# Loading and quantising the feed-forward weights in three parts, and the order of the down-projection matmuls with their waits

A Trainium2 kernel in raw Bass, reviewed for correctness before it was run.

## The reference

~~~python
import numpy as np
import jax
import jax.numpy as jnp
def _softmax(x, axis=-1):
    return jax.nn.softmax(x, axis=axis)
def _gelu(x):
    return jax.nn.gelu(x, approximate=True)
def _silu(x):
    return jax.nn.silu(x)
def _sigmoid(x):
    return jax.nn.sigmoid(x)
def _layernorm(x, axis=-1, eps=1e-05):
    m = jnp.mean(x, axis=axis, keepdims=True)
    v = jnp.var(x, axis=axis, keepdims=True)
    return (x - m) / jnp.sqrt(v + eps)
def _scatter_add(tgt, idx, src, axis=0):
    return tgt.at[idx].add(src)
def _segment_sum(src, seg, n):
    return jax.ops.segment_sum(src, seg, n)
kernel_name = 'mk_decoder_postln_d1_seqx_r4_d3a475'
def setup_inputs(seed: int=0):
    np.random.seed(seed)
    _w = jnp.asarray
    def _rec_inputs():
        import jax
        import jax.numpy as jnp
        _rk = jax.random.key(seed)
        x = -0.0002928 + 1 * jax.random.normal(jax.random.fold_in(_rk, 1), (128, 128, 256), jnp.float32)
        _lenS = 128 - jax.random.randint(jax.random.fold_in(_rk, 7), (128,), 0, max(1, 128 // 4) + 1, jnp.int32)
        _lenS2 = 128 - jax.random.randint(jax.random.fold_in(_rk, 8), (128,), 0, max(1, 128 // 4) + 1, jnp.int32)
        _ctx_1024P = jax.random.normal(jax.random.fold_in(_rk, 11), (128, 16, 256), jnp.float32)
        _ctx_1024c = jax.random.dirichlet(jax.random.fold_in(_rk, 511), 0.3 * jnp.ones((16,), jnp.float32), (128, 128))
        _ctx_1024t = jnp.einsum('bsk,bkd->bsd', _ctx_1024c, _ctx_1024P)
        _ctx_1024t = _ctx_1024t * jax.lax.rsqrt(jnp.mean(jnp.square(_ctx_1024t)) + 1e-12) * 0.953939
        ctx_1024 = 4.13588e-05 + 0.999923 * (_ctx_1024t + 0.3 * jax.random.normal(jax.random.fold_in(_rk, 611), (128, 128, 256), jnp.float32))
        return (x, ctx_1024)
    x, ctx_1024 = _rec_inputs()
    def _L0_attn_setup():
        import jax, jax.numpy as jnp
        import numpy as np
        MODEL_DIM = 256
        HEADS = 16
        HEAD_DIM = MODEL_DIM // HEADS
        B, T = (2, 512)
        TB_LEN = 125
        key = jax.random.key(seed)
        ks = jax.random.split(key, 12)
        s = 0.02
        d = MODEL_DIM
        return {'x': jax.random.normal(ks[0], (B, T, d), dtype=jnp.float32), 'Wq': jax.random.normal(ks[1], (d, d), dtype=jnp.float32) * s, 'bq': jnp.zeros((d,), jnp.float32), 'Wk': jax.random.normal(ks[2], (d, d), dtype=jnp.float32) * s, 'bk': jnp.zeros((d,), jnp.float32), 'Wv': jax.random.normal(ks[3], (d, d), dtype=jnp.float32) * s, 'bv': jnp.zeros((d,), jnp.float32), 'Wo': jax.random.normal(ks[4], (d, d), dtype=jnp.float32) * s, 'bo': jnp.zeros((d,), jnp.float32), 'et_gate': jax.random.normal(ks[5], (1, 1, 1), dtype=jnp.float32), 'is_gate': jax.random.normal(ks[6], (1, 1, 1), dtype=jnp.float32), 'time_bias': jnp.linspace(-1.0, 1.0, TB_LEN, dtype=jnp.float32).reshape(1, 1, TB_LEN)}
    _L0_attn_all = _L0_attn_setup()
    _L0_attn_in = {k: v for k, v in _L0_attn_all.items() if k in ('Wq', 'bq', 'Wk', 'bk', 'Wv', 'bv', 'Wo', 'bo', 'et_gate', 'is_gate', 'time_bias')}
    del _L0_attn_all
    def _L0_xattn_setup():
        import jax, jax.numpy as jnp
        import numpy as np
        HIDDEN = 256
        NUM_HEADS = 16
        HEAD_DIM = HIDDEN // NUM_HEADS
        key = jax.random.key(seed)
        k1, k2, k3, k4, k5, k6 = jax.random.split(key, 6)
        B, SQ, SKV = (4, 256, 512)
        s = HIDDEN ** (-0.5)
        return {'xq': jax.random.normal(k1, (B, SQ, HIDDEN), jnp.float32), 'xkv': jax.random.normal(k2, (B, SKV, HIDDEN), jnp.float32), 'Wq': jax.random.normal(k3, (HIDDEN, HIDDEN), jnp.float32) * s, 'Wkv': jax.random.normal(k4, (2 * HIDDEN, HIDDEN), jnp.float32) * s, 'Wout': jax.random.normal(k5, (HIDDEN, HIDDEN), jnp.float32) * s, 'bout': jax.random.normal(k6, (HIDDEN,), jnp.float32) * 0.01}
    _L0_xattn_all = _L0_xattn_setup()
    _L0_xattn_in = {k: v for k, v in _L0_xattn_all.items() if k in ('Wq', 'Wkv', 'Wout', 'bout')}
    del _L0_xattn_all
    def _L0_ffn_setup():
        import jax, jax.numpy as jnp
        import numpy as np
        BLOCK = 16
        _GRID = jnp.array([0.0, 0.5, 1.0, 1.5, 2.0, 3.0, 4.0, 6.0], dtype=jnp.float32)
        _MID = jnp.array([0.25, 0.75, 1.25, 1.75, 2.5, 3.5, 5.0], dtype=jnp.float32)
        def fp4_quant_dequant(x):
            shape = x.shape
            xb = x.reshape(shape[:-1] + (shape[-1] // BLOCK, BLOCK))
            scale = jnp.max(jnp.abs(xb), axis=-1, keepdims=True) / 6.0
            scale = jnp.maximum(scale, jnp.float32(1e-12))
            xn = xb / scale
            idx = jnp.searchsorted(_MID, jnp.abs(xn))
            q = _GRID[idx] * jnp.sign(xn) * scale
            return q.reshape(shape)
        def fp4_linear(x, w):
            xq = fp4_quant_dequant(x)
            wq = fp4_quant_dequant(w)
            return jnp.einsum('bsk,nk->bsn', xq, wq)
        key = jax.random.key(seed)
        k1, k2, k3, k4 = jax.random.split(key, 4)
        H, I = (256, 704)
        x = jax.random.normal(k1, (4, 1024, H), dtype=jnp.float32)
        w_gate = jax.random.normal(k2, (I, H), dtype=jnp.float32) * 0.02
        w_up = jax.random.normal(k3, (I, H), dtype=jnp.float32) * 0.02
        w_down = jax.random.normal(k4, (H, I), dtype=jnp.float32) * 0.02
        return {'x': x, 'w_gate': w_gate, 'w_up': w_up, 'w_down': w_down}
    _L0_ffn_all = _L0_ffn_setup()
    _L0_ffn_in = {k: v for k, v in _L0_ffn_all.items() if k in ('w_gate', 'w_up', 'w_down')}
    del _L0_ffn_all
    return {'x': x, 'ctx_1024': ctx_1024, 'L0_attn_Wq': _L0_attn_in['Wq'], 'L0_attn_bq': _L0_attn_in['bq'], 'L0_attn_Wk': _L0_attn_in['Wk'], 'L0_attn_bk': _L0_attn_in['bk'], 'L0_attn_Wv': _L0_attn_in['Wv'], 'L0_attn_bv': _L0_attn_in['bv'], 'L0_attn_Wo': _L0_attn_in['Wo'], 'L0_attn_bo': _L0_attn_in['bo'], 'L0_attn_et_gate': _L0_attn_in['et_gate'], 'L0_attn_is_gate': _L0_attn_in['is_gate'], 'L0_attn_time_bias': _L0_attn_in['time_bias'], 'L0_xattn_Wq': _L0_xattn_in['Wq'], 'L0_xattn_Wkv': _L0_xattn_in['Wkv'], 'L0_xattn_Wout': _L0_xattn_in['Wout'], 'L0_xattn_bout': _L0_xattn_in['bout'], 'L0_ffn_w_gate': _L0_ffn_in['w_gate'], 'L0_ffn_w_up': _L0_ffn_in['w_up'], 'L0_ffn_w_down': _L0_ffn_in['w_down']}
def reference(x, ctx_1024, L0_attn_Wq, L0_attn_bq, L0_attn_Wk, L0_attn_bk, L0_attn_Wv, L0_attn_bv, L0_attn_Wo, L0_attn_bo, L0_attn_et_gate, L0_attn_is_gate, L0_attn_time_bias, L0_xattn_Wq, L0_xattn_Wkv, L0_xattn_Wout, L0_xattn_bout, L0_ffn_w_gate, L0_ffn_w_up, L0_ffn_w_down):
    import jax
    import jax.numpy as jnp
    def _L0_attn_ref(x, Wq, bq, Wk, bk, Wv, bv, Wo, bo, et_gate, is_gate, time_bias):
        import jax, jax.numpy as jnp
        import numpy as np
        MODEL_DIM = 256
        HEADS = 16
        HEAD_DIM = MODEL_DIM // HEADS
        B, T = (2, 512)
        TB_LEN = 125
        Bb, Tt, D = x.shape
        H, hd = (HEADS, HEAD_DIM)
        Q = (x @ Wq.T + bq).reshape(Bb, Tt, H, hd).transpose(0, 2, 1, 3)
        K = (x @ Wk.T + bk).reshape(Bb, Tt, H, hd).transpose(0, 2, 1, 3)
        V = (x @ Wv.T + bv).reshape(Bb, Tt, H, hd).transpose(0, 2, 1, 3)
        scores = jnp.einsum('bhqd,bhkd->bhqk', Q, K) / jnp.sqrt(jnp.float32(hd))
        pos = jnp.arange(Tt)[None, :] - jnp.arange(Tt)[:, None]
        idx = jnp.clip(pos + TB_LEN // 2, 0, TB_LEN - 1)
        tp = time_bias[:, :, idx]
        tp = jnp.squeeze(tp, axis=1)[None, None]
        scores = scores + jax.nn.sigmoid(et_gate) * tp + is_gate
        attn = jax.nn.softmax(scores, axis=-1)
        context = jnp.matmul(attn, V)
        context = context.transpose(0, 2, 1, 3, 4).reshape(Bb, Tt, D)
        return context @ Wo.T + bo
    def _L0_xattn_ref(xq, xkv, Wq, Wkv, Wout, bout):
        import jax, jax.numpy as jnp
        import numpy as np
        HIDDEN = 256
        NUM_HEADS = 16
        HEAD_DIM = HIDDEN // NUM_HEADS
        B, SQ, H = xq.shape
        SKV = xkv.shape[1]
        scale = HEAD_DIM ** (-0.5)
        q = (xq @ Wq.T).reshape(B, SQ, NUM_HEADS, HEAD_DIM)
        kv = (xkv @ Wkv.T).reshape(B, SKV, 2, NUM_HEADS, HEAD_DIM)
        k, v = (kv[:, :, 0], kv[:, :, 1])
        att = jax.nn.softmax(jnp.einsum('bxhd,byhd->bhxy', q, k) * scale, axis=-1)
        x = jnp.einsum('bhxy,byhd->bxhd', att, v).reshape(B, SQ, H)
        return x @ Wout.T + bout
    def _L0_ffn_ref(x, w_gate, w_up, w_down):
        import jax, jax.numpy as jnp
        import numpy as np
        BLOCK = 16
        _GRID = jnp.array([0.0, 0.5, 1.0, 1.5, 2.0, 3.0, 4.0, 6.0], dtype=jnp.float32)
        _MID = jnp.array([0.25, 0.75, 1.25, 1.75, 2.5, 3.5, 5.0], dtype=jnp.float32)
        def fp4_quant_dequant(x):
            shape = x.shape
            xb = x.reshape(shape[:-1] + (shape[-1] // BLOCK, BLOCK))
            scale = jnp.max(jnp.abs(xb), axis=-1, keepdims=True) / 6.0
            scale = jnp.maximum(scale, jnp.float32(1e-12))
            xn = xb / scale
            idx = jnp.searchsorted(_MID, jnp.abs(xn))
            q = _GRID[idx] * jnp.sign(xn) * scale
            return q.reshape(shape)
        def fp4_linear(x, w):
            xq = fp4_quant_dequant(x)
            wq = fp4_quant_dequant(w)
            return jnp.einsum('bsk,nk->bsn', xq, wq)
        gate = fp4_linear(x, w_gate)
        y = fp4_linear(x, w_up)
        h = jax.nn.silu(gate) * y
        return fp4_linear(h, w_down)
    x = _layernorm(x + _L0_attn_ref(x, L0_attn_Wq, L0_attn_bq, L0_attn_Wk, L0_attn_bk, L0_attn_Wv, L0_attn_bv, L0_attn_Wo, L0_attn_bo, L0_attn_et_gate, L0_attn_is_gate, L0_attn_time_bias), axis=-1)
    x = _layernorm(x + _L0_xattn_ref(x, ctx_1024, L0_xattn_Wq, L0_xattn_Wkv, L0_xattn_Wout, L0_xattn_bout), axis=-1)
    x = _layernorm(x + _L0_ffn_ref(x, L0_ffn_w_gate, L0_ffn_w_up, L0_ffn_w_down), axis=-1)
    return x
_drawn_inputs = setup_inputs
def setup_inputs(seed=0):
    import zlib
    import numpy as np
    out = dict(_drawn_inputs(seed))
    spreads = {'L0_attn_bq': (0.0, 0.8),
     'L0_attn_bk': (0.0, 0.8),
     'L0_attn_bv': (0.0, 0.289),
     'L0_attn_bo': (0.0, 0.1)}
    factors = {'L0_attn_Wq': 8.0,
     'L0_attn_Wk': 8.0,
     'L0_attn_Wv': 6.286,
     'L0_attn_time_bias': 8.0,
     'L0_xattn_bout': 5.937}
    for name, (base, spread) in spreads.items():
        noise = np.random.default_rng([zlib.crc32(name.encode()), seed]).standard_normal(out[name].shape)
        drawn = base * np.exp(spread * noise) if base else spread * noise
        out[name] = jnp.asarray(drawn.astype(out[name].dtype))
    for name, factor in factors.items():
        out[name] = (out[name] * factor).astype(out[name].dtype)
    return out
~~~

## The kernel before

This version passed the check below.

Parts that the change does not touch are left out, as marked.

~~~python
from contextlib import ExitStack
import concourse.bass as bass
from concourse import mybir
ALU = mybir.AluOpType
ACT = mybir.ActivationFunctionType
AX_X = mybir.AxisListType.X
F32 = mybir.dt.float32
F16 = mybir.dt.float16
BF16 = mybir.dt.bfloat16
U32 = mybir.dt.uint32
P = 128
D = 256
KC = D // P
H = 16
HD = D // H
ROWS = 32
GROUPS = P // ROWS
PER_BANK = H // GROUPS
I = 704
IP = 768
IC = IP // P
HALF = I // 2
BLK = 16
LEAD = 3
LAG = H + 1
SCALE = HD ** -0.5
EPS = 1e-5
TINY = 1e-12
NUDGE = 1.0 + 2.0 ** -22
EXPONENT = 0x7F800000
W_SCALE = 16.0
F_SCALE = 64.0
H_BITS = 6
PARTS = ((0, 0), (0, 1), (1, 0))
ROUND_HALF = 1.5 * 2.0 ** 22
SEMS = (
    "weights_in gates_in init_done sig_tanh wq_done wt_filled wt_high wt_split w_high w_split bias_done "
    "xt_in xt_high_a xt_split_a ctx_out qk_a k_a kq_low_a v_ps_a v_a max_ps_a0 max_ps_a1 max_a0 max_a1 seed_a0 seed_a1 mt_ps_a mt_a score_a0 score_a1 exp_a0 exp_a1 "
    "pv_a ct_a tok_a rden_a ctxn_a "
    "x_in att_in mem_in mem_high mem_split y_out cn_ps_o cn_o wo_o res_o xb_o x1 x1_split "
    "xt_ps_b xt_b qk_b k_b kq_low_b v_ps_b v_b max_ps_b0 max_ps_b1 max_b0 max_b1 mt_ps_b mt_b score_b0 score_b1 exp_b0 exp_b1 "
    "pv_b ct_b tok_b rden_b ctxn_b cn_ps_n cn_n wo_n res_n xb_n x2 x2_kept "
    "xq_c xt_ps_c xt_c gate0 up0 gate1 up1 tanh0 tanh1 h0 h1 rnd0 rnd1 hf0 hf1 hh0 hh1 hq0 hq1 xq_high xq_split x1_high "
    "ht_ps0 ht_ps1 ht0 ht1 down_c res_f y "
    "half_stat_o half_stat_n half_stat_f stat_o stat_n stat_f var_o var_n var_f rstd_o rstd_n rstd_f dve_step_r pool_step_r"
).split()
def build(nc, xt, x, ctxt, w_self, w_cross, w_ffn, cols, rows_bc, tbias, consts, negsel, out):
    n_a = xt.shape[0] - 1
    n_r = x.shape[0]
    groups = n_a // H
    assert H == 16 and n_a == groups * H
    ctx_dram = nc.dram_tensor("ctx_dram", (H, n_a * P * HD), F32, kind="Internal").ap()
    es = ExitStack()
    with es:
        def sb(name, shape, dt=F32):
            return es.enter_context(nc.sbuf_tensor(name, shape, dt))
        s = {n: es.enter_context(nc.semaphore(n)) for n in SEMS}
        scores = es.enter_context(nc.psum_tensor("scores", [P, GROUPS, 512], F32))
        work = es.enter_context(nc.psum_tensor("work", [P, 4, 512], F32))
        wself = sb("wself", [P, 4, KC, D])
        wcross = sb("wcross", [P, 4, KC, D])
        wraw = sb("wraw", [P, 3 * IP * KC])
        wnorm = sb("wnorm", [P, 3 * IP * KC])
        wmagic = sb("wmagic", [P, 3 * IP * KC])
        wamax = sb("wamax", [P, 3 * IP * KC // BLK])
        wscale = sb("wscale", [P, 3 * IP * KC // BLK])
        wrecip = sb("wrecip", [P, 3 * IP * KC // BLK])
        wself16 = sb("wself16", [P, 2, 3, KC, D], F16)
        wcross16 = sb("wcross16", [P, 2, 3, KC, D], F16)
        wgu = sb("wgu", [P, 2, KC, 2 * I], F16)
        wdn = sb("wdn", [P, 2, IC, D], F16)
        ident = sb("ident", [P, P])
        ident16 = sb("ident16", [P, P], F16)
# ... lines 74 to 86 left out
        sig = sb("sig", [P, 2])
        bias_qk = sb("bias_qk", [P, PER_BANK, P], F16)
        bias_kq = sb("bias_kq", [P, P])
        neg_half = sb("neg_half", [P, 1])
# ... lines 91 to 129 left out
        xm_c = sb("xm_c", [P, D])
        xs_c = sb("xs_c", [P, 4, D // BLK])
        xq = sb("xq", [P, D])
        xq16 = sb("xq16", [P, 2, D], F16)
# ... lines 134 to 137 left out
        hm = sb("hm", [P, 2, HALF])
        hs = sb("hs", [P, 2, 4, HALF // BLK])
        hq = sb("hq", [P, 2, HALF])
        hq16 = sb("hq16", [P, 2, IP], F16)
        hqt16 = sb("hqt16", [P, 2, IC, P], F16)
        y_sb = sb("y_sb", [P, D])
        def flat(t):
            return t[:, :, :].rearrange("p c n -> p (c n)")
        def blocks(ap):
            return ap.rearrange("p (n e) -> p n e", e=BLK)
        def spread(ap, n):
            return ap.unsqueeze(2).broadcast_to([P, n, BLK])
        def steps(eng, step):
            def numbers(i):
                return eng.snap(i), eng.snap(i + 1)
            step((0, 1), None, True, True)
            with eng.Fori(1, LAG) as i:
                step(numbers(i), None, False, True)
            step((LAG, LAG + 1), (0, 1), False, True)
            with eng.Fori(LAG + 1, n_a) as i:
                step(numbers(i), numbers(i - LAG), False, False)
            with eng.Fori(n_a - LAG, n_r) as r:
                step(None, numbers(r), False, False)
        def over(first, eng, old):
            def last(name):
                if not first:
                    eng.wait_ge(s[name], old)
            return last
        def ffn_weight(part, f):
            if f < 4:
                return wgu[:, part, f % 2, (f // 2) * I:(f // 2 + 1) * I], I
            return wdn[:, part, 3 * (f - 4):3 * (f - 3), :].rearrange("p c n -> p (c n)"), IP
        fills = [scores[:, 0:2, :], scores[:, 2:4, :], work[:, 0:2, :], work[:, 2:4, :]]
        block = es.enter_context(nc.Block())
        @block.sync
        def _(sp):
            sp.dma_start(wraw[:, :], w_ffn).then_inc(s["gates_in"], 16)
            for dst, src in ((wself[:, :, :, :], w_self), (wcross[:, :, :, :], w_cross),
                             (ident[:, :], consts[:, 0:P]), (cst[:, 0:2], consts[:, P:P + 2]),
                             (a.e[:, :, :, :], negsel), (col[:, :], cols),
                             (bv_row[:, :], rows_bc[:, 2 * D:3 * D]),
                             (qk_row[:, :], rows_bc[:, 3 * D:5 * D]), (bo_row[:, :], rows_bc[:, 0:D]), (bout_row[:, :], rows_bc[:, D:2 * D]),
                             (tb[:, :, :], tbias)):
                sp.dma_start(dst, src).then_inc(s["weights_in"], 16)
            ctx_heads = ctx_dram.rearrange("h (b t d) -> b t h d", t=P, d=HD)
            att_tiles = ctx_dram.rearrange("h (g t n) -> (h g) t n", t=P, n=D)
            sp.dma_start(xt_a[:, :, :], xt[0]).then_inc(s["xt_in"], 16)
            sp.dma_start(mem_t[:, :, :], ctxt[0]).then_inc(s["mem_in"], 16)
            def step(ja, jr, first_a, first_r):
                if jr:
                    r, nr = jr
                    last_r = over(first_r, sp, r)
                    tile = (r & (H - 1)) * groups + ((r >> 4) & (groups - 1))
                    if not first_r:
                        sp.wait_ge(s["y"], r)
                        sp.dma_start(out[r - 1], y_sb[:, :]).then_inc(s["y_out"], 16)
                    sp.wait_ge(s["ctx_out"], 16 * (ja[0] if ja else n_a))
                    last_r("cn_ps_o")
                    last_r("xb_o")
                    sp.dma_start(x_o[:, :], x[r]).then_inc(s["x_in"], 16)
                    sp.dma_start(att[:, :], att_tiles[tile]).then_inc(s["att_in"], 16)
                if ja:
                    i, na = ja
                    sp.wait_ge(s["xt_split_a"], na)
                    sp.dma_start(xt_a[:, :, :], xt[na]).then_inc(s["xt_in"], 16)
                if jr:
                    sp.wait_ge(s["mem_split"], nr)
                    sp.dma_start(mem_t[:, :, :], ctxt[nr]).then_inc(s["mem_in"], 16)
                if ja:
                    sp.wait_ge(s["ctxn_a"], na)
                    sp.dma_start(ctx_heads[i], a.ctx[:, :, :]).then_inc(s["ctx_out"], 16)
            steps(sp, step)
            sp.wait_ge(s["y"], n_r)
            sp.dma_start(out[n_r - 1], y_sb[:, :]).then_inc(s["y_out"], 16)
            sp.wait_ge(s["y_out"], 16 * n_r)
        LOADED = 16 * 11
        @block.tensor
        def _(pe):
            pe.wait_ge(s["weights_in"], LOADED)
            pe.wait_ge(s["wq_done"], 1)
            for f in range(6):
                if f >= 4:
                    pe.wait_ge(s["wt_split"], f - 3)
                dst = fills[f % 4].rearrange("p b n -> p (b n)")
                for t in range(6):
                    if f < 4:
                        at = (f // 2) * IC * D + t * D + (f % 2) * P
                    else:
                        at = 2 * IC * D + (t % 2) * IP + (3 * (f - 4) + t // 2) * P
                    ins = pe.transpose(dst[:, t * P:(t + 1) * P], wnorm[:, at:at + P], ident[:, :])
                ins.then_inc(s["wt_filled"], 1)
            pe.wait_ge(s["wt_split"], 6)
            pe.wait_ge(s["w_split"], 2)
            pe.wait_ge(s["bias_done"], 1)
            pe.wait_ge(s["init_done"], 4)
            def heads_project(bank, w, src_q, src_k, biased):
                for c in range(2 * KC):
                    src = src_q if c < KC else src_k
                    if biased:
                        pe.matmul(bank[:, c * P:(c + 1) * P], qk_bias[:, c * P:(c + 1) * P], ones[:, :],
                                  start=True, stop=False)
                    for kc in range(KC):
                        for n, (x_part, w_part) in enumerate(PARTS):
                            ins = pe.matmul(bank[:, c * P:(c + 1) * P],
                                            w[:, w_part, c // KC, kc, (c % KC) * P:(c % KC + 1) * P],
                                            src[:, x_part, kc, :],
                                            start=(not biased and kc == 0 and n == 0),
                                            stop=(kc == KC - 1 and n == len(PARTS) - 1))
                return ins
            def by_token(bank, lhs, w):
                for c in range(KC):
                    ins = pe.matmul(bank[:, 0:D], lhs[:, c, :], w[:, c, :], start=(c == 0), stop=(c == KC - 1))
                return ins
            def by_token_split(bank, lhs, w, chunks, width):
                for c in range(chunks):
                    for n, (x_part, w_part) in enumerate(PARTS):
                        ins = pe.matmul(bank[:, 0:width], lhs[:, x_part, c, :], w(w_part, c),
                                        start=(c == 0 and n == 0), stop=(c == chunks - 1 and n == len(PARTS) - 1))
                return ins
            def head_at(t, group, idx):
                r = slice(ROWS * group, ROWS * (group + 1))
                return t.q[r, :, idx % 2, idx // 2, :], t.k[r, :, idx // 2, :]
            def pass_one(t, pair, biased):
                for g in (2 * pair, 2 * pair + 1):
                    if biased:
                        pe.matmul(scores[:, g, :], ident4[:, :], bias_qk[:, :, :].rearrange("p h n -> p (h n)"),
                                  start=True, stop=False, skip_group_check=True)
                for idx in range(PER_BANK):
                    for g in (2 * pair, 2 * pair + 1):
                        q, k = head_at(t, g, idx)
                        ins = pe.matmul(scores[:, g, idx * P:(idx + 1) * P], q[:, 0, :], k[:, 0, :],
                                        start=not biased and idx == 0, stop=True, skip_group_check=True)
                return ins
            def pass_two(t, pair, seeded):
                for idx in range(PER_BANK):
                    for g in (2 * pair, 2 * pair + 1):
                        q, k = head_at(t, g, idx)
# ... lines 275 to 291 left out
            def turn(bank, src, n):
                for c in range(n):
                    ins = pe.transpose(bank[:, c * P:(c + 1) * P], src[:, c * P:(c + 1) * P], ident[:, :])
                return ins
            def turn_split(bank, src, part, first, n):
                to = bank.bitcast(F16)
                for c in range(n):
# ... lines 299 to 301 left out
            def gate_up(half, gate_bank, up_bank, up_bank_free=None):
                for kind, bank in ((0, gate_bank), (1, up_bank)):
# ... lines 304 to 306 left out
                    ins = by_token_split(bank, xqt16, lambda part, c: wgu[:, part, c, at:at + HALF], KC, HALF)
                    ins.then_inc(s[("gate", "up")[kind] + str(half)], 1)
            def project_qk_a(now):
                pe.wait_ge(s["xt_split_a"], now)
                heads_project(work[:, 0, :], wself16, xt16_a, xt16_a, True).then_inc(s["qk_a"], 1)
            project_qk_a(1)
            def step(ja, jr, first_a, first_r):
# ... lines 314 to 389 left out
                    if not jr:
                        project_qk_a(na + 1)
                def project_v():
                    by_token_split(bank[3], mem16, lambda part, c: wcross16[:, part, 2, c, :], KC, D)\
                        .then_inc(s["v_ps_b"], 1)
                def turn_h(part, to):
                    turn_split(to, hq16, part, 0, IC).then_inc(s["ht_ps" + str(part)], 1)
                def turn_att():
                    pe.wait_ge(s["att_in"], nr * 16)
                    turn(bank[2], att, KC).then_inc(s["cn_ps_o"], 1)
                def project_att(to):
                    pe.wait_ge(s["cn_o"], nr)
                    by_token(to, no.cn, wself[:, 3, :, :]).then_inc(s["wo_o"], 1)
                def turn_shifts(to):
                    pe.wait_ge(s["max_b1"], nr)
                    turn(to, flat(b.mx), 1).then_inc(s["mt_ps_b"], 1)
                def turn_x2():
                    pe.wait_ge(s["xq_split"], nr)
                    turn_split(bank[2], xq16, 0, 0, KC)
                    turn_split(bank[2][:, D // 2:], xq16, 1, 0, KC).then_inc(s["xt_ps_c"], 1)
                def down():
                    by_token_split(bank[3], hqt16, lambda part, c: wdn[:, part, c, :], IC, D)\
                        .then_inc(s["down_c"], 1)
                if jr and ja:
                    pe.wait_ge(s["exp_a0"], na)
                    pass_one(b, 0, False).then_inc(s["max_ps_b0"], 1)
                    project_v()
                    pe.wait_ge(s["h1"], nr)
                    turn_att()
                    pe.wait_ge(s["exp_a1"], na)
                    pass_one(b, 1, False).then_inc(s["max_ps_b1"], 1)
                if ja:
                    pe.wait_ge(s["v_a"], na)
                    pe.wait_ge(s["exp_a0"], na)
                    last_a("ct_a")
                    if jr:
                        pe.wait_ge(s["v_b"], nr)
                    attend(a, bank[3], lambda: pe.wait_ge(s["exp_a1"], na)).then_inc(s["pv_a"], 1)
                if jr and ja:
                    pe.wait_ge(s["res_n"], nr)
                    project_att(bank[1])
                    pe.wait_ge(s["ct_a"], na)
                    turn_shifts(bank[3])
                    pe.wait_ge(s["hq1"], nr)
                    turn_h(0, bank[0])
                    turn_h(1, bank[2])
                    pe.wait_ge(s["mt_b"], nr)
                    pass_two(b, 0, False).then_inc(s["score_b0"], 1)
                    pe.wait_ge(s["res_o"], nr)
                if ja:
                    pe.wait_ge(s["ct_a"], na)
                    last_a("ctxn_a")
                    turn(bank[1], flat(a.ct), 4).then_inc(s["tok_a"], 1)
                if jr and ja:
                    pe.wait_ge(s["ht1"], nr)
                    down()
                    pass_two(b, 1, False).then_inc(s["score_b1"], 1)
                    turn_x2()
                if not ja:
                    project_v()
                    pe.wait_ge(s["h1"], nr)
                    turn_att()
                    project_att(bank[0])
                    turn_shifts(bank[2])
                    pe.wait_ge(s["mt_b"], nr)
                    for pair in range(2):
                        pass_two(b, pair, False).then_inc(s["score_b" + str(pair)], 1)
                    pe.wait_ge(s["v_b"], nr)
                    pe.wait_ge(s["hq1"], nr)
                    turn_h(0, bank[3])
                    pe.wait_ge(s["res_n"], nr)
                    turn_h(1, bank[1])
                    pe.wait_ge(s["ht1"], nr)
                    down()
                    turn_x2()
            steps(pe, step)
        @block.scalar
        def _(act):
            act.wait_ge(s["weights_in"], LOADED)
            act.activation(sig[:, 0:1], col[:, 0:1], ACT.Tanh, scale=0.5).then_inc(s["sig_tanh"], 1)
            for dst, src in ((wself16, wself), (wcross16, wcross)):
                act.activation(dst[:, 0, :, :, :], src[:, 0:3, :, :], ACT.Copy, scale=W_SCALE).then_inc(s["w_high"], 1)
            for f in range(6):
                act.wait_ge(s["wt_filled"], f + 1)
                src = fills[f % 4].rearrange("p b n -> p (b n)")
                dst, n = ffn_weight(0, f)
                act.activation(dst, src[:, 0:n], ACT.Copy, scale=F_SCALE).then_inc(s["wt_high"], 1)
            act.wait_ge(s["bias_done"], 1)
            act.wait_ge(s["init_done"], 4)
            def copy_heads(t, n, bank, last):
                last("score_" + n + "1")
                for m in range(2):
                    act.activation(flat(t.q[:, 0, m, :, :]), bank[:, 0:KC * P], ACT.Copy, scale=cst[:, 2 + m:3 + m])
                act.activation(flat(t.k[:, 0, :, :]), bank[:, KC * P:2 * KC * P], ACT.Copy, scale=1.0 / W_SCALE)\
                   .then_inc(s["k_" + n], 1)
            def copy_v(t, n, bank, now):
                act.wait_ge(s["v_ps_" + n], now)
                act.wait_ge(s["pv_" + n], now)
                act.activation(t.v[:, :, 0:HD], bank[:, 0:D].rearrange("p (h d) -> p h d", h=H),
                               ACT.Copy, scale=1.0 / W_SCALE).then_inc(s["v_" + n], 1)
            def copy_shift(t, n, bank, now, last):
                act.wait_ge(s["mt_ps_" + n], now)
                last("score_" + n + "1")
                act.activation(t.mt[:, :], bank[:, 0:P], ACT.Copy).then_inc(s["mt_" + n], 1)
            def seed(pair, now):
                act.wait_ge(s["max_a" + str(pair)], now)
                act.activation(scores[:, 2 * pair:2 * pair + 2, :].rearrange("p g (h n) -> p (g h) n", n=P),
                               bias_kq[:, :].unsqueeze(1).broadcast_to([P, 2 * PER_BANK, P]),
                               ACT.Copy).then_inc(s["seed_a" + str(pair)], 1)
            def exponentials(t, n, pair, now):
                act.wait_ge(s["score_" + n + str(pair)], now)
                act.activation(t.e[:, 2 * pair:2 * pair + 2, :, :].rearrange("p g h n -> p (g h n)"),
                               scores[:, 2 * pair:2 * pair + 2, :].rearrange("p g n -> p (g n)"),
                               ACT.Exp, scale=SCALE).then_inc(s["exp_" + n + str(pair)], 1)
            def copy_context(t, n, bank, now, last):
                act.wait_ge(s["pv_" + n], now)
# ... lines 506 to 511 left out
            def gate_tanh(half, bank, now, last):
                act.wait_ge(s["gate" + str(half)], now)
                last("h" + str(half))
                act.activation(th[:, half, :], bank[:, 0:HALF], ACT.Tanh, scale=0.5 / F_SCALE)\
                   .then_inc(s["tanh" + str(half)], 1)
            def high_of_h(half, now, last):
# ... lines 518 to 527 left out
            def step(ja, jr, first_a, first_r):
# ... lines 529 to 555 left out
                if jr:
                    gate_tanh(1, bank[2], nr, last_r)
                    copy_normalised(nb, "n", bank[3], nr, last_r)
                    high_of_h(0, nr, last_r)
                def copy_h(part, src):
                    act.wait_ge(s["ht_ps" + str(part)], nr)
                    last_r("down_c")
                    act.activation(flat(hqt16[:, part, :, :]), src.bitcast(F16)[:, 0:IP], ACT.Copy)\
                       .then_inc(s["ht" + str(part)], 1)
                if ja:
                    last_a("pv_a")
                    exponentials(a, "a", 0, na)
                    exponentials(a, "a", 1, na)
                    if not jr:
                        act.wait_ge(s["qk_a"], na + 1)
                        copy_heads(a, "a", bank[0], lambda name: act.wait_ge(s[name], na))
                if jr:
                    copy_v(b, "b", bank[3], nr)
# ... lines 574 to 610 left out
        def _(pool):
            for t in (a, b):
                pool.memset(t.mx[:, :, :], 0.0)
                pool.memset(t.v[:, :, HD + 1:ROWS], 0.0)
                pool.memset(t.v[:, :, HD:HD + 1], 1.0).then_inc(s["init_done"], 1)
            pool.memset(neg_half[:, :], -0.5)
            pool.memset(ones[:, :], 1.0)
# ... lines 618 to 620 left out
            pool.memset(b.e[:, :, :, :], 1.0)
            pool.memset(hq16[:, :, I:IP], 0.0).then_inc(s["init_done"], 2)
            pool.wait_ge(s["init_done"], 4)
            pool.wait_ge(s["weights_in"], LOADED)
            links = [0]
            per_step = [0]
            def link(ins, at):
                links[0] += 1
                ins.then_inc(s["pool_step_r"], 1)
                pool.wait_ge(s["pool_step_r"], at + links[0])
            def dequantise(half, nr, last, at):
# ... lines 632 to 634 left out
                pool.tensor_tensor(blocks(hq[:, half, :]), blocks(tg[:, half, :]),
                                   spread(hs[:, half, 1, :], HALF // BLK), ALU.mult).then_inc(s["hf" + str(half)], 1)
            def low_part(half, nr):
                to = slice(half * HALF, (half + 1) * HALF)
# ... lines 639 to 646 left out
            def lows_of_tile(src, dst, high, low, now):
                pool.wait_ge(s[high], now)
                pool.tensor_tensor(dst[:, 1, :, :], src[:, :, :], dst[:, 0, :, :], ALU.subtract).then_inc(s[low], 1)
            lows_of_tile(xt_a, xt16_a, "xt_high_a", "xt_split_a", 1)
            lows_of_tile(mem_t, mem16, "mem_high", "mem_split", 1)
            def step(ja, jr, first_a, first_r):
# ... lines 653 to 669 left out
                def low_x2():
                    pool.wait_ge(s["xq_high"], nr)
                    pool.tensor_tensor(xq16[:, 1, :], xq[:, :], xq16[:, 0, :], ALU.subtract)\
                        .then_inc(s["xq_split"], 1)
                if ja:
# ... lines 675 to 689 left out
                pool.wait_ge(s["x1_high"], nr)
                pool.tensor_tensor(x1_16[:, 1, :], x1[:, :], x1_16[:, 0, :], ALU.subtract).then_inc(s["x1_split"], 1)
                rsqrt_var(nf, "f", nr)
                per_step[0] = links[0]
            steps(pool, step)
        @block.vector
        def _(dve):
            links = [0]
            def link(ins, at):
                links[0] += 1
                ins.then_inc(s["dve_step_r"], 1)
                dve.wait_ge(s["dve_step_r"], at + links[0])
            def round_blocks(src, nb, f, norm, magic, amax, scale, nudged, recip, at, g=0):
                link(dve.tensor_reduce(amax, src, AX_X, ALU.max, apply_absolute_value=True), at)
                dve.tensor_scalar(scale, amax, 2.0 ** (g - f) / 6.0, TINY * 2 ** g, ALU.mult, ALU.max)
                link(dve.tensor_scalar(nudged, amax, NUDGE / 6.0, NUDGE * TINY * 2 ** f, ALU.mult, ALU.max), at)
                link(dve.reciprocal(recip, nudged), at)
                link(dve.tensor_tensor(blocks(norm), src, spread(recip, nb), ALU.mult), at)
                link(dve.tensor_scalar(magic.bitcast(U32), norm.bitcast(U32), EXPONENT, None, ALU.bitwise_and), at)
                link(dve.tensor_scalar(magic, magic, 1.0, ROUND_HALF, ALU.max, ALU.mult), at)
                return dve.tensor_tensor(norm, norm, magic, ALU.add)
            nw = 3 * IP * KC // BLK
            dve.wait_ge(s["gates_in"], 16)
            link(round_blocks(blocks(wraw[:, :]), nw, 0, wnorm[:, :], wmagic[:, :], wamax[:, :], wscale[:, :],
                              wrecip[:, :], wrecip[:, :], 0), 0)
            link(dve.tensor_tensor(wnorm[:, :], wnorm[:, :], wmagic[:, :], ALU.subtract), 0)
            link(dve.tensor_tensor(blocks(wnorm[:, :]), blocks(wnorm[:, :]), spread(wscale[:, :], nw), ALU.mult), 0)
            dve.sem_inc(s["wq_done"], 1)
            dve.wait_ge(s["weights_in"], LOADED)
            for n, (dst, src) in enumerate(((wself16, wself), (wcross16, wcross))):
                dve.wait_ge(s["w_high"], n + 1)
                dve.scalar_tensor_tensor(dst[:, 1, :, :, :], src[:, 0:3, :, :], W_SCALE, dst[:, 0, :, :, :],
                                         ALU.mult, ALU.subtract).then_inc(s["w_split"], 1)
            link(dve.tensor_scalar(qk_bias[:, :], qk_row[:, :], W_SCALE, None, ALU.mult), 0)
            link(dve.scalar_tensor_tensor(qk_mid[:, :], qk_row[:, :], W_SCALE, qk_bias[:, :], ALU.mult, ALU.subtract), 0)
            link(dve.tensor_scalar(qk_mid[:, :], qk_mid[:, :], col[:, 3:4], None, ALU.mult), 0)
            link(dve.scalar_tensor_tensor(qk_bias[:, :], qk_bias[:, :], col[:, 2:3], qk_mid[:, :], ALU.mult, ALU.add), 0)
            dve.tensor_scalar(cst[:, 2:4], cst[:, 0:2], 1.0 / W_SCALE, None, ALU.mult)
            dve.tensor_copy(ident16[:, :], ident[:, :])
            dve.tensor_copy(negsel_b[:, :, :], a.e[:, :, :, :].rearrange("p g n k -> p (g n) k"))
            dve.tensor_scalar(ident4[:, :], ident[:, :], 4.0, None, ALU.mult)
            dve.wait_ge(s["sig_tanh"], 1)
            link(dve.tensor_scalar(sig[:, 1:2], sig[:, 0:1], 1.0, 0.5, ALU.add, ALU.mult), 0)
            link(dve.tensor_scalar(bfull[:, :, :], tb[:, :, :], sig[:, 1:2], col[:, 1:2], ALU.mult, ALU.add), 0)
            def four(ap):
                return ap.unsqueeze(1).broadcast_to([P, PER_BANK, P])
            dve.tensor_copy(bias_qk[:, :, :], four(bfull[:, 0, :]))
            dve.tensor_scalar(bias_kq[:, :], bfull[:, 1, :], 4.0, None, ALU.mult).then_inc(s["bias_done"], 1)
            for f in range(6):
                dve.wait_ge(s["wt_high"], f + 1)
                dst, n = ffn_weight(1, f)
                dve.scalar_tensor_tensor(dst, fills[f % 4].rearrange("p b n -> p (b n)")[:, 0:n], F_SCALE,
                                         ffn_weight(0, f)[0], ALU.mult, ALU.subtract).then_inc(s["wt_split"], 1)
            dve.wait_ge(s["init_done"], 4)
            set_up = links[0]
            per_step = [0]
            def low_heads(t, n, bank, now, last):
                dve.wait_ge(s["k_" + n], now)
                last("score_" + n + "1")
                for m in range(2):
                    dve.scalar_tensor_tensor(flat(t.q[:, 1, m, :, :]), bank[:, 0:KC * P], cst[:, 2 + m:3 + m],
                                             flat(t.q[:, 0, m, :, :]), ALU.mult, ALU.subtract)
                dve.scalar_tensor_tensor(flat(t.k[:, 1, :, :]), bank[:, KC * P:2 * KC * P], 1.0 / W_SCALE,
                                         flat(t.k[:, 0, :, :]), ALU.mult, ALU.subtract).then_inc(s["kq_low_" + n], 1)
            def maxima(t, n, now, last):
                last("mt_ps_" + n)
                for pair in range(2):
                    dve.wait_ge(s["max_ps_" + n + str(pair)], now)
                    dve.tensor_reduce(t.mx[:, 2 * pair:2 * pair + 2, 0:PER_BANK],
                                      scores[:, 2 * pair:2 * pair + 2, :].rearrange("p g (h k) -> p g h k", k=P),
                                      AX_X, ALU.max).then_inc(s["max_" + n + str(pair)], 1)
            def normalise_context(t, n, bank, now, used):
# ... lines 762 to 766 left out
                dve.tensor_tensor(t.ctx[:, :, :], heads[:, :, 0:HD],
                                  t.rden[:, :].unsqueeze(2).broadcast_to([P, H, HD]), ALU.mult)\
                   .then_inc(s["ctxn_" + n], 1)
            def add_stats(bank, res, t, n, now, scale=None):
                if scale:
                    dve.scalar_tensor_tensor(t.r[:, :], bank[:, 0:D], scale, res[:, :], ALU.mult, ALU.add)\
# ... lines 773 to 776 left out
                dve.bn_stats(t.st[:, :], t.r[:, :]).then_inc(s["half_stat_" + n], 1)
                dve.wait_ge(s["init_done"], 4)
                dve.wait_ge(s["half_stat_" + n], now)
                dve.bn_aggr(t.mv[:, :], t.st[:, :]).then_inc(s["stat_" + n], 1)
# ... lines 781 to 798 left out
            def step(ja, jr, first_a, first_r):
# ... lines 800 to 812 left out
                def biased_v():
                    dve.wait_ge(s["v_ps_a"], na)
                    last_a("pv_a")
                    dve.scalar_tensor_tensor(a.v[:, :, 0:HD], bank[2][:, 0:D].rearrange("p (h d) -> p h d", h=H),
                                             1.0 / W_SCALE, bv_row[:, :].rearrange("p (h d) -> p h d", h=H),
                                             ALU.mult, ALU.add).then_inc(s["v_a"], 1)
                if ja:
                    if jr:
                        biased_v()
                    maxima(a, "a", na, last_a)
                    if not jr:
                        biased_v()
                        low_heads(a, "a", bank[0], na + 1, lambda name: dve.wait_ge(s[name], na))
                def stats_two():
                    dve.wait_ge(s["wo_n"], nr)
# ... lines 828 to 871 left out
                if jr:
# ... lines 873 to 876 left out
                    normed(x1_16[:, 0, :], no, "o", nr).then_inc(s["x1_high"], 1)
                    dve.wait_ge(s["down_c"], nr)
                    last_r("x2_kept")
                    add_stats(bank[3], x2_f, nf, "f", nr, 1.0 / (F_SCALE * 2 ** H_BITS))
# ... lines 881 to 883 left out
                    per_step[0] = links[0]
            low_heads(a, "a", work[:, 0, :], 1, lambda name: None)
            steps(dve, step)
def kernel(x, ctx_1024, L0_attn_Wq, L0_attn_bq, L0_attn_Wk, L0_attn_bk, L0_attn_Wv, L0_attn_bv, L0_attn_Wo,
# ... lines 888 to 894 left out
    B = x.shape[0]
    tile0 = np.zeros((1, P, D), f)
    def wide(v):
        return np.ascontiguousarray(v.transpose(0, 2, 1).reshape(len(v), KC, P, P).transpose(0, 2, 1, 3))
    def turned(w):
        return np.asarray(w).T.reshape(KC, P, D).transpose(1, 0, 2)
    order = np.arange(B).reshape(H, B // H).T.reshape(-1)
    x_pad = np.concatenate([x[order]] + [tile0] * LEAD)
    ctx_pad = np.concatenate([tile0, ctx[order]] + [tile0] * LEAD)
# ... lines 904 to 906 left out
    def by_row(w, tiles, width):
        p = np.zeros((tiles * P, width), f)
        p[:w.shape[0], :w.shape[1]] = w
        return p.reshape(tiles, P, width).transpose(1, 0, 2).reshape(P, tiles * width)
    w_ffn = np.concatenate([by_row(np.asarray(L0_ffn_w_gate), IC, D), by_row(np.asarray(L0_ffn_w_up), IC, D),
                            by_row(np.asarray(L0_ffn_w_down), D // P, IP)], axis=1)
    cols = np.zeros((P, 4), f)
    cols[:, 0] = np.asarray(L0_attn_et_gate).reshape(-1)
    cols[:, 1] = np.asarray(L0_attn_is_gate).reshape(-1)
    cols[0, 2] = cols[1, 3] = 1.0
    rows_bc = np.empty((P, 5 * D), f)
    for n, row in enumerate((L0_attn_bo, L0_xattn_bout, L0_attn_bv, L0_attn_bq, L0_attn_bk)):
        rows_bc[:, n * D:(n + 1) * D] = np.asarray(row)
    tbl = np.asarray(L0_attn_time_bias).reshape(-1)
    at = np.clip(np.arange(P)[None, :] - np.arange(P)[:, None] + len(tbl) // 2, 0, len(tbl) - 1)
    tbias = np.stack([tbl[at], tbl[at.T]], axis=1)
    consts = np.zeros((P, P + 2), f)
    consts[:, :P] = np.eye(P)
    consts[:, P] = (np.arange(P) // HD) % 2 == 0
    consts[:, P + 1] = (np.arange(P) // HD) % 2 == 1
    negsel = np.zeros((P, H, P), f)
    for g in range(GROUPS):
        for n in range(PER_BANK):
            negsel[ROWS * g + n, g * PER_BANK + n, :] = -1.0
    arrays = {"xt": wide(np.concatenate([x, tile0])), "x": x_pad, "ctxt": wide(ctx_pad), "w_self": w_self, "w_cross": w_cross,
              "w_ffn": w_ffn, "cols": cols, "rows_bc": rows_bc, "tbias": tbias, "consts": consts, "negsel": negsel.reshape(P, GROUPS, PER_BANK, P)}
    arrays = {n: np.ascontiguousarray(v) for n, v in arrays.items()}
    nc = bacc.Bacc("TRN2", target_bir_lowering=False, num_devices=1)
    aps = {n: nc.dram_tensor(n, v.shape, mybir.dt.from_np(v.dtype), kind="ExternalInput").ap()
           for n, v in arrays.items()}
    out = nc.dram_tensor("out", (B + LEAD, P, D), F32, kind="ExternalOutput").ap()
    build(nc, out=out, **aps)
    r = run_bass_kernel_spmd(nc, [arrays], core_ids=[0])
    y = np.empty((B, P, D), f)
    y[order] = r.results[0]["out"][LEAD:]
    return y
~~~

## The change

The start-up work on the feed-forward weights becomes a pipeline. The single load of `wraw` is cut into gate, up and down thirds, the Vector engine quantises each third as it arrives, and TensorE starts transposing a matrix as soon as that matrix is done. In the steady loop, `down()` runs the two products that need only the high half of the hidden activations as soon as `ht0` is met, and waits for `ht1` only before the third product. Both changes aim to shorten stalls without altering the arithmetic beyond the order of summation.

~~~diff
--- before.py
+++ after.py
@@ -33,9 +33,9 @@
 H_BITS = 6
 PARTS = ((0, 0), (0, 1), (1, 0))
 ROUND_HALF = 1.5 * 2.0 ** 22
 SEMS = (
-    "weights_in gates_in init_done sig_tanh wq_done wt_filled wt_high wt_split w_high w_split bias_done "
+    "weights_in ffn_in init_done sig_tanh wq_done wt_filled wt_high wt_split w_high w_split bias_done "
     "xt_in xt_high_a xt_split_a ctx_out qk_a k_a kq_low_a v_ps_a v_a max_ps_a0 max_ps_a1 max_a0 max_a1 seed_a0 seed_a1 mt_ps_a mt_a score_a0 score_a1 exp_a0 exp_a1 "
     "pv_a ct_a tok_a rden_a ctxn_a "
     "x_in att_in mem_in mem_high mem_split y_out cn_ps_o cn_o wo_o res_o xb_o x1 x1_split "
     "xt_ps_b xt_b qk_b k_b kq_low_b v_ps_b v_b max_ps_b0 max_ps_b1 max_b0 max_b1 mt_ps_b mt_b score_b0 score_b1 exp_b0 exp_b1 "
@@ -166,13 +166,15 @@
         def ffn_weight(part, f):
             if f < 4:
                 return wgu[:, part, f % 2, (f // 2) * I:(f // 2 + 1) * I], I
             return wdn[:, part, 3 * (f - 4):3 * (f - 3), :].rearrange("p c n -> p (c n)"), IP
+        thirds = [slice(n * IP * KC, (n + 1) * IP * KC) for n in range(3)]
         fills = [scores[:, 0:2, :], scores[:, 2:4, :], work[:, 0:2, :], work[:, 2:4, :]]
         block = es.enter_context(nc.Block())
         @block.sync
         def _(sp):
-            sp.dma_start(wraw[:, :], w_ffn).then_inc(s["gates_in"], 16)
+            for third in thirds:
+                sp.dma_start(wraw[:, third], w_ffn[:, third]).then_inc(s["ffn_in"], 16)
             for dst, src in ((wself[:, :, :, :], w_self), (wcross[:, :, :, :], w_cross),
                              (ident[:, :], consts[:, 0:P]), (cst[:, 0:2], consts[:, P:P + 2]),
                              (a.e[:, :, :, :], negsel), (col[:, :], cols),
                              (bv_row[:, :], rows_bc[:, 2 * D:3 * D]),
@@ -213,10 +215,10 @@
         LOADED = 16 * 11
         @block.tensor
         def _(pe):
             pe.wait_ge(s["weights_in"], LOADED)
-            pe.wait_ge(s["wq_done"], 1)
             for f in range(6):
+                pe.wait_ge(s["wq_done"], f // 2 + 1)
                 if f >= 4:
                     pe.wait_ge(s["wt_split"], f - 3)
                 dst = fills[f % 4].rearrange("p b n -> p (b n)")
                 for t in range(6):
@@ -407,10 +409,16 @@
                     pe.wait_ge(s["xq_split"], nr)
                     turn_split(bank[2], xq16, 0, 0, KC)
                     turn_split(bank[2][:, D // 2:], xq16, 1, 0, KC).then_inc(s["xt_ps_c"], 1)
                 def down():
-                    by_token_split(bank[3], hqt16, lambda part, c: wdn[:, part, c, :], IC, D)\
-                        .then_inc(s["down_c"], 1)
+                    pe.wait_ge(s["ht0"], nr)
+                    for n, (h_part, w_part) in enumerate(PARTS):
+                        if h_part:
+                            pe.wait_ge(s["ht1"], nr)
+                        for c in range(IC):
+                            ins = pe.matmul(bank[3][:, 0:D], hqt16[:, h_part, c, :], wdn[:, w_part, c, :],
+                                            start=(n == 0 and c == 0), stop=(n == len(PARTS) - 1 and c == IC - 1))
+                    ins.then_inc(s["down_c"], 1)
                 if jr and ja:
                     pe.wait_ge(s["exp_a0"], na)
                     pass_one(b, 0, False).then_inc(s["max_ps_b0"], 1)
                     project_v()
@@ -440,9 +448,8 @@
                     pe.wait_ge(s["ct_a"], na)
                     last_a("ctxn_a")
                     turn(bank[1], flat(a.ct), 4).then_inc(s["tok_a"], 1)
                 if jr and ja:
-                    pe.wait_ge(s["ht1"], nr)
                     down()
                     pass_two(b, 1, False).then_inc(s["score_b1"], 1)
                     turn_x2()
                 if not ja:
@@ -458,9 +465,8 @@
                     pe.wait_ge(s["hq1"], nr)
                     turn_h(0, bank[3])
                     pe.wait_ge(s["res_n"], nr)
                     turn_h(1, bank[1])
-                    pe.wait_ge(s["ht1"], nr)
                     down()
                     turn_x2()
             steps(pe, step)
         @block.scalar
@@ -707,15 +713,16 @@
                 link(dve.tensor_tensor(blocks(norm), src, spread(recip, nb), ALU.mult), at)
                 link(dve.tensor_scalar(magic.bitcast(U32), norm.bitcast(U32), EXPONENT, None, ALU.bitwise_and), at)
                 link(dve.tensor_scalar(magic, magic, 1.0, ROUND_HALF, ALU.max, ALU.mult), at)
                 return dve.tensor_tensor(norm, norm, magic, ALU.add)
-            nw = 3 * IP * KC // BLK
-            dve.wait_ge(s["gates_in"], 16)
-            link(round_blocks(blocks(wraw[:, :]), nw, 0, wnorm[:, :], wmagic[:, :], wamax[:, :], wscale[:, :],
-                              wrecip[:, :], wrecip[:, :], 0), 0)
-            link(dve.tensor_tensor(wnorm[:, :], wnorm[:, :], wmagic[:, :], ALU.subtract), 0)
-            link(dve.tensor_tensor(blocks(wnorm[:, :]), blocks(wnorm[:, :]), spread(wscale[:, :], nw), ALU.mult), 0)
-            dve.sem_inc(s["wq_done"], 1)
+            nw = IP * KC // BLK
+            for n, third in enumerate(thirds):
+                norm, magic, per_block = wnorm[:, third], wmagic[:, third], slice(n * nw, (n + 1) * nw)
+                amax, scale, recip = wamax[:, per_block], wscale[:, per_block], wrecip[:, per_block]
+                dve.wait_ge(s["ffn_in"], 16 * (n + 1))
+                link(round_blocks(blocks(wraw[:, third]), nw, 0, norm, magic, amax, scale, recip, recip, 0), 0)
+                link(dve.tensor_tensor(norm, norm, magic, ALU.subtract), 0)
+                dve.tensor_tensor(blocks(norm), blocks(norm), spread(scale, nw), ALU.mult).then_inc(s["wq_done"], 1)
             dve.wait_ge(s["weights_in"], LOADED)
             for n, (dst, src) in enumerate(((wself16, wself), (wcross16, wcross))):
                 dve.wait_ge(s["w_high"], n + 1)
                 dve.scalar_tensor_tensor(dst[:, 1, :, :, :], src[:, 0:3, :, :], W_SCALE, dst[:, 0, :, :, :],
@@ -928,9 +935,10 @@
     for g in range(GROUPS):
         for n in range(PER_BANK):
             negsel[ROWS * g + n, g * PER_BANK + n, :] = -1.0
     arrays = {"xt": wide(np.concatenate([x, tile0])), "x": x_pad, "ctxt": wide(ctx_pad), "w_self": w_self, "w_cross": w_cross,
-              "w_ffn": w_ffn, "cols": cols, "rows_bc": rows_bc, "tbias": tbias, "consts": consts, "negsel": negsel.reshape(P, GROUPS, PER_BANK, P)}
+              "w_ffn": w_ffn, "cols": cols, "rows_bc": rows_bc, "tbias": tbias, "consts": consts,
+              "negsel": negsel.reshape(P, GROUPS, PER_BANK, P)}
     arrays = {n: np.ascontiguousarray(v) for n, v in arrays.items()}
     nc = bacc.Bacc("TRN2", target_bir_lowering=False, num_devices=1)
     aps = {n: nc.dram_tensor(n, v.shape, mybir.dt.from_np(v.dtype), kind="ExternalInput").ap()
            for n, v in arrays.items()}
~~~

## The check

The check is the build for the chip, then a run in the instruction-level simulator with its race detector on. The run must end, and the outputs must be finite and agree with the reference within bounds. The ways it can end:

A. it passes
B. a data race: two accesses to the same memory (SBUF, PSUM or DRAM) that nothing orders, a PSUM bank conflict among them
C. a semaphore race: a wait that different increments can meet, or an increment or clear that is not ordered with a wait and can change what the wait sees
D. deadlock or hang: instructions wait on each other for ever, whether the build finds the cycle, the simulator stops, or the run times out
E. NaN or inf turns up in an output or on the way
F. wrong values: finite, but they differ from the reference by more than the check allows
G. a read of memory that was never written or still holds another tile's data, or an access out of bounds
H. the build refuses the kernel: no space, an operand or instruction that the hardware rules do not allow, or a check of the builder such as low-precision accumulation
I. the chip stops the program with an error

## The review, before the run

**1. `ffn_in`, the highest risk.** SP issues three loads back to back, with no wait between them: `sp.dma_start(wraw[:, third], w_ffn[:, third]).then_inc(s["ffn_in"], 16)`. DVE then waits `dve.wait_ge(s["ffn_in"], 16 * (n + 1))`, that is 16, 32 and 48.

All three loads can be in flight when the wait for 16 is evaluated. Up to 48 increments are then outstanding, and nothing says which 16 come first. The Trainium skill's page "DMA: Bandwidth & Descriptors" says that the 16 counts come from engines that finish independently. It also says that with two DMAs in flight on one semaphore, a wait for 16·(k+1) can pass before DMA k has landed.

For example, 15 counts from the gate load and one from the up load reach 16 while one engine's share of the gate third is still missing. The first `tensor_reduce` over `wraw[:, third]` then has no proven order against the load. Only the wait for 48 is unambiguous.

The rest of the kernel avoids this. `weights_in` is shared by 11 loads but is waited on only at its total, `LOADED = 16 * 11`. `x_in` and `att_in` are separate semaphores. The `xt_in` and `mem_in` loads in the loop are issued only after `xt_split_a` or `mem_split` shows that the previous tile was consumed. The old `gates_in` covered a single load. No surviving line orders one third's load before the next, so this suspicion stays open.

**2. `wq_done`.** DVE increments it once per third on the final multiply, in program order, and PE waits `f // 2 + 1`, so 1, 1, 2, 2, 3, 3. IC·D = IP·KC = 1536. Thus f = 0, 1 read columns 0–1535, f = 2, 3 read 1536–3071, and f = 4, 5 read 3072–4607. Each read lies inside the third it waited for. Safe.

**3. DVE chain inside a third.** `nw` is 96, and the per-block slices cover 288 columns without overlap. Every dependent step keeps its `link`. The last multiply has no link, but the next third touches disjoint slices of `wnorm`, `wmagic`, `wamax`, `wscale` and `wrecip`. `set_up` is taken from `links[0]`, so the longer start-up is counted. Safe.

**4. Fill banks and deadlock.** f = 4 and 5 reuse fills 0 and 1 behind `wt_split` 1 and 2, which follow both the ACT and the DVE reads. DVE reaches `wq_done` = 3 without waiting on PE or ACT, so there is no cycle.

**5. `down()` in the overlapped step.** `bank[3]` last held the shifts, and PE waits for `mt_b` before `down()`, so ACT's read is finished. ACT may still be reading `bank[2]` for `ht1`, but that is another bank. The `ht1` wait falls before `turn_x2` rewrites `bank[2]`.

**6. `down()` in the drain steps.** `turn_h(0, bank[3])` is read by ACT before it raises `ht0`, and `down()` waits for `ht0` before its first matmul. `turn_h(1, bank[1])` is in a different bank. Safe.

**7. Accumulation.** There are 18 matmuls, with `start` only at n = 0, c = 0 and `stop` only at the last. No other PE instruction intervenes. `h_part` is 1 only for the third entry of `PARTS`, so `ht1` is waited on once. ACT rewrites `hqt16` only after `last_r("down_c")`. `ht0` and `ht1` each rise once per step, and ACT cannot run ahead because it needs PE's next `ht_ps`.

**8. Shapes and numerics.** Thirds of 1536 columns divide by 16, so no quantisation block straddles a boundary. Reordering fp32 sums of the same products is harmless. The `negsel` edit is only a line break.

**Least trust:** the intermediate waits on `ffn_in`. A checker that treats loads on one queue as finishing in order would accept them. One that follows independent completions reports that different increments can meet the wait.

A 22%, B 8%, C 63%, D 2%, E 1%, F 1%, G 1%, H 1%, I 1%.

Forecast: C.

## The result

The version failed with a semaphore race.

~~~text
SemaphoreRace: DVE (I-2114) waits for semaphore $101 ffn_in >= 16, which can be met by SP (I-52) (incremented it to 16) and also by SP (I-54) (incremented it to 48): on hardware the wait may pass after either.
~~~

## The repair

A later version passed the same check. Against the failing version:

~~~diff
--- before.py
+++ after.py
@@ -28,19 +28,19 @@
 TINY = 1e-12
 NUDGE = 1.0 + 2.0 ** -22
 EXPONENT = 0x7F800000
 W_SCALE = 16.0
 F_SCALE = 64.0
 H_BITS = 6
 PARTS = ((0, 0), (0, 1), (1, 0))
 ROUND_HALF = 1.5 * 2.0 ** 22
 SEMS = (
-    "weights_in ffn_in init_done sig_tanh wq_done wt_filled wt_high wt_split w_high w_split bias_done "
+    "weights_in gate_in up_in down_in init_done sig_tanh wq_done wt_filled wt_high wt_split w_high w_split bias_done "
     "xt_in xt_high_a xt_split_a ctx_out qk_a k_a kq_low_a v_ps_a v_a max_ps_a0 max_ps_a1 max_a0 max_a1 seed_a0 seed_a1 mt_ps_a mt_a score_a0 score_a1 exp_a0 exp_a1 "
     "pv_a ct_a tok_a rden_a ctxn_a "
     "x_in att_in mem_in mem_high mem_split y_out cn_ps_o cn_o wo_o res_o xb_o x1 x1_split "
     "xt_ps_b xt_b qk_b k_b kq_low_b v_ps_b v_b max_ps_b0 max_ps_b1 max_b0 max_b1 mt_ps_b mt_b score_b0 score_b1 exp_b0 exp_b1 "
     "pv_b ct_b tok_b rden_b ctxn_b cn_ps_n cn_n wo_n res_n xb_n x2 x2_kept "
     "xq_c xt_ps_c xt_c gate0 up0 gate1 up1 tanh0 tanh1 h0 h1 rnd0 rnd1 hf0 hf1 hh0 hh1 hq0 hq1 xq_high xq_split x1_high "
     "ht_ps0 ht_ps1 ht0 ht1 down_c res_f y "
     "half_stat_o half_stat_n half_stat_f stat_o stat_n stat_f var_o var_n var_f rstd_o rstd_n rstd_f dve_step_r pool_step_r"
 ).split()
@@ -166,20 +166,20 @@
         def ffn_weight(part, f):
             if f < 4:
                 return wgu[:, part, f % 2, (f // 2) * I:(f // 2 + 1) * I], I
             return wdn[:, part, 3 * (f - 4):3 * (f - 3), :].rearrange("p c n -> p (c n)"), IP
         thirds = [slice(n * IP * KC, (n + 1) * IP * KC) for n in range(3)]
         fills = [scores[:, 0:2, :], scores[:, 2:4, :], work[:, 0:2, :], work[:, 2:4, :]]
         block = es.enter_context(nc.Block())
         @block.sync
         def _(sp):
-            for third in thirds:
-                sp.dma_start(wraw[:, third], w_ffn[:, third]).then_inc(s["ffn_in"], 16)
+            for name, third in zip(("gate_in", "up_in", "down_in"), thirds):
+                sp.dma_start(wraw[:, third], w_ffn[:, third]).then_inc(s[name], 16)
             for dst, src in ((wself[:, :, :, :], w_self), (wcross[:, :, :, :], w_cross),
                              (ident[:, :], consts[:, 0:P]), (cst[:, 0:2], consts[:, P:P + 2]),
                              (a.e[:, :, :, :], negsel), (col[:, :], cols),
                              (bv_row[:, :], rows_bc[:, 2 * D:3 * D]),
                              (qk_row[:, :], rows_bc[:, 3 * D:5 * D]), (bo_row[:, :], rows_bc[:, 0:D]), (bout_row[:, :], rows_bc[:, D:2 * D]),
                              (tb[:, :, :], tbias)):
                 sp.dma_start(dst, src).then_inc(s["weights_in"], 16)
             ctx_heads = ctx_dram.rearrange("h (b t d) -> b t h d", t=P, d=HD)
             att_tiles = ctx_dram.rearrange("h (g t n) -> (h g) t n", t=P, n=D)
@@ -712,19 +712,19 @@
                 link(dve.reciprocal(recip, nudged), at)
                 link(dve.tensor_tensor(blocks(norm), src, spread(recip, nb), ALU.mult), at)
                 link(dve.tensor_scalar(magic.bitcast(U32), norm.bitcast(U32), EXPONENT, None, ALU.bitwise_and), at)
                 link(dve.tensor_scalar(magic, magic, 1.0, ROUND_HALF, ALU.max, ALU.mult), at)
                 return dve.tensor_tensor(norm, norm, magic, ALU.add)
             nw = IP * KC // BLK
             for n, third in enumerate(thirds):
                 norm, magic, per_block = wnorm[:, third], wmagic[:, third], slice(n * nw, (n + 1) * nw)
                 amax, scale, recip = wamax[:, per_block], wscale[:, per_block], wrecip[:, per_block]
-                dve.wait_ge(s["ffn_in"], 16 * (n + 1))
+                dve.wait_ge(s[("gate_in", "up_in", "down_in")[n]], 16)
                 link(round_blocks(blocks(wraw[:, third]), nw, 0, norm, magic, amax, scale, recip, recip, 0), 0)
                 link(dve.tensor_tensor(norm, norm, magic, ALU.subtract), 0)
                 dve.tensor_tensor(blocks(norm), blocks(norm), spread(scale, nw), ALU.mult).then_inc(s["wq_done"], 1)
             dve.wait_ge(s["weights_in"], LOADED)
             for n, (dst, src) in enumerate(((wself16, wself), (wcross16, wcross))):
                 dve.wait_ge(s["w_high"], n + 1)
                 dve.scalar_tensor_tensor(dst[:, 1, :, :, :], src[:, 0:3, :, :], W_SCALE, dst[:, 0, :, :, :],
                                          ALU.mult, ALU.subtract).then_inc(s["w_split"], 1)
             link(dve.tensor_scalar(qk_bias[:, :], qk_row[:, :], W_SCALE, None, ALU.mult), 0)
~~~

## Why

**The fault.** Two lines cause it together. SP issues three loads in a row that add to one semaphore: `sp.dma_start(wraw[:, third], w_ffn[:, third]).then_inc(s["ffn_in"], 16)`, inside `for third in thirds`. DVE tries to tell the loads apart by count: `dve.wait_ge(s["ffn_in"], 16 * (n + 1))`.

**How the message comes about.** The loop has three trips of 16, so `ffn_in` runs 16, 32, 48, and nothing else increments it. The wait named, `ffn_in >= 16`, is trip n = 0, the one that guards the gate third.

SP does not wait between the loads, and no line makes one start after another has landed. All three can be in flight when DVE evaluates the wait. In the simulated run I-52 brought the count to 16 and I-54 brought it to 48. Since the order of completion is not fixed, the tool says the wait may pass after either. A passed wait therefore does not prove that the gate third is in `wraw`.

The checker speaks of whole increments. The Trainium skill's page "DMA: Bandwidth & Descriptors" describes a finer form, in which the 16 counts come from up to 16 engines that finish independently. With 128 partitions on both sides all 16 take part. Suppose 14 engines have posted one count for the gate load, one engine has posted for both the gate and up loads, and the last engine has posted none. The sum is 14 + 2 = 16 and the wait passes while that last engine's share of the gate third is missing.

The same reasoning covers the wait for 32 on trip n = 1, because counts from all three loads may make up the 32. Only the wait for 48 needs every count.

**The repair.** It declares `gate_in up_in down_in`, gives each load its own with `.then_inc(s[name], 16)`, and waits `dve.wait_ge(s[("gate_in", "up_in", "down_in")[n]], 16)`. Each semaphore now receives exactly 16 in the whole program, all from one load, so reaching 16 means that this load has fully landed. That is a cure: the ambiguity is gone, and the three loads may still overlap and finish in any order.

**What has nothing to do with it.** The repair leaves these lines of the change as they were, and the later version passes with them:
- the `wq_done` waits in thirds,
- the quantising loop over `thirds` apart from its wait,
- the reordered `down()` with its split `ht0` and `ht1` waits,
- the reformatted `negsel` line.

The version before the change also had one load on `gates_in` with one wait for 16, which has no such ambiguity.

**What is not settled.** The message names only the first wait; whether the wait for 32 would be reported as well is not shown. Why it names I-54 and not the increment to 32 is not shown either. The numbers fit I-52 as the gate load and I-54 as the down load in code order, but the message gives only their counts. Whether the simulated values were right in the failing run is also not shown.

Waiting for 48 before the first third, or holding each load back until the one before it has landed, should also remove the ambiguity, at the cost of overlap (both not run).

## On a chip

Yes, it can do harm: the Trainium skill's page "DMA: Bandwidth & Descriptors" reports that two loads in flight on one semaphore let the earlier wait pass on trn2 with 1–8 partitions of a freshly landed chunk still stale. Here DVE could quantise stale bytes of `wraw` and silently leave wrong feed-forward weights for the whole run. No chip run of this kernel is shown.

## The review in hindsight

The review was right in letter and in place. The deciding step was "All three loads can be in flight when the wait for 16 is evaluated": it looked for a line that orders one third's load before the next and found none. It also worked a count (15 + 1) that reaches 16 with the gate third incomplete.

Comparing the kernel's other DMA semaphores strengthened the case. `weights_in` is shared by 11 loads but is waited on only at `LOADED = 16 * 11`, and the loop's loads wait until the previous tile is consumed. The new waits for 16 and 32 follow neither pattern.

It also foresaw, in the terms of outcome C, what the tool reported: "different increments can meet the wait". Its clearance of `wq_done`, the fill banks and `down()` agrees with the later run, in which those lines pass unchanged. No real flaw shows.

## What to carry to other kernels

When one DMA is split into several so that a consumer can start early, give each piece that is waited on separately its own semaphore. A semaphore shared by DMAs in flight together supports only a wait for the full total; a wait for 16·(n + 1) below that total does not identify the n-th load, even when one engine issues them in order. For each DMA semaphore, add up the increments that may be outstanding when the wait is evaluated and ask whether any other set of them could meet it.
